# A change to a kernel

A Trainium2 kernel in raw Bass. Each change is traced through the code before it is run; then its result is given, and at the end why.

## The inputs

From the reference program:

~~~python
kernel_name = 'mk_decoder_postln_d1_seqx_r4_80d229'
~~~

The reference program's inputs, by name, type and shape:

~~~text
x: float32 [8, 512, 256]
ctx_1024: float32 [8, 1601, 256]
L0_attn_pos_phases: float32 [4096, 256]
L0_attn_Wpv: float32 [256, 256]
L0_attn_bpv: float32 [256]
L0_attn_Wk: float32 [256, 256]
L0_attn_bk: float32 [256]
L0_attn_Wkv: float32 [256, 256]
L0_attn_bkv: float32 [256]
L0_attn_Wg1: float32 [512, 256]
L0_attn_bg1: float32 [256]
L0_attn_Wg2: float32 [256, 1]
L0_attn_bg2: float32 [1]
L0_attn_Wb1: float32 [256, 128]
L0_attn_bb1: float32 [128]
L0_attn_Wb2: float32 [128, 2]
L0_attn_bb2: float32 [2]
L0_attn_ln_g: float32 [256]
L0_attn_ln_b: float32 [256]
L0_attn_Wo: float32 [256, 256]
L0_attn_bo: float32 [256]
L0_xattn_Wq: float32 [256, 256]
L0_xattn_bq: float32 [256]
L0_xattn_Wk: float32 [256, 256]
L0_xattn_bk: float32 [256]
L0_xattn_Wv: float32 [256, 256]
L0_xattn_bv: float32 [256]
L0_xattn_Wo: float32 [256, 256]
L0_xattn_bo: float32 [256]
L0_ffn_Wr: float32 [256, 8]
L0_ffn_br: float32 [8]
L0_ffn_W1: float32 [8, 256, 1024]
L0_ffn_b1: float32 [8, 1024]
L0_ffn_W2: float32 [8, 1024, 256]
L0_ffn_b2: float32 [8, 256]
~~~

## The kernel

This version passes the check below. Parts that the changes do not touch are left out, as marked.

~~~python
import math
from contextlib import ExitStack
import concourse.bass as bass
from concourse import mybir
P = 128
# ... lines 6 to 11 stand in the diff
class Steps:
    def __init__(self, before):
        self.before, self.n = before, 0
    def next(self):
        self.n += 1
        return self.before + self.n
# ... lines 18 to 21 left out
def decoder_layer(nc, a, out):
    B, L, D = a["x"].shape
    S = a["ctxT"].shape[-1]
    S_REAL = a["S_REAL"]
    H = 16
    DH = D // H
    C = D // P
    TT = L // P
    E = a["W1"].shape[0]
    HID = a["W1"].shape[-1]
    HC = HID // P
# ... lines 33 to 45 left out
    ROUND = 1.5 * 2.0 ** 23
    PI_DOWN = 3.1415925
    EPS = 1e-5
    SCALE = 1.0 / math.sqrt(DH)
    ROOT_D = math.sqrt(D)
    assert C == 2 and TT == 4 and B % 2 == 0 and G == 4 and E == 8
    q_parts = nc.dram_tensor("q_parts", [PARTS, B, D, L], BF16, kind="Internal").ap()
# ... lines 53 to 58 stand in the diff
            return top.enter_context(nc.semaphore(name))
        def tensors(ctx):
            def sb(name, shape, dt=F32):
                return ctx.enter_context(nc.sbuf_tensor(name, shape, dt))
            return sb
        psum = top.enter_context(nc.psum_tensor("psum", [P, 8, 512], F32))
        sb = tensors(top)
        ident = sb("ident", [P, P])
        mean_w = sb("mean_w", [P, P])
        eps_col = sb("eps_col", [P, 1])
# ... lines 69 to 71 left out
        iota8 = sb("iota8", [P, E])
        router_w = sb("router_w", [P, C, E])
# ... lines 74 to 79 stand in the diff
        BB1, BG2, BW_A, BW_B, WG2, WB2 = 16, 17, 18, 19, 20, 22
        BO, XBO, XBV, _ = range(4)
        consts_loaded = sem("consts_loaded")
        N_CONSTS = 0
        consts_made = sem("consts_made")
        ident_zeroed = sem("ident_zeroed")
        derived_ready = sem("derived_ready")
        def wait_alone(eng, *waits):
            for _, n in waits:
                eng.to_reg(n)
            eng.wait_ge(consts_made, 1)
            for s, n in waits:
                eng.wait_ge(s, n)
        with ExitStack() as ctx:
# ... lines 94 to 165 left out
            x2bo_ready, pool_split, q_split, q_stored, x1_stored, y_ready = (
                sem(n) for n in ("x2bo_ready", "pool_split", "q_split", "q_stored", "x1_stored", "y_ready"))
            consts = [
                (cols[:], a["cols"]),
                (rows[:], a["rows"].rearrange("(o n) d -> o n d", o=1).to_broadcast([P, 4, D])),
                (router_w[:], a["Wr"].rearrange("(c p) e -> p c e", p=P)),
# ... lines 172 to 177 stand in the diff
            ] + [(t[:], a[n].rearrange("(c p) d -> p c d", p=P)) for t, n in (
                (wpv, "Wpv"), (wk, "Wk"), (wkv, "Wkv"), (wo, "Wo"), (wq, "xWq"))]
            N_CONSTS = 16 * len(consts)
            DVE_MIX_STEPS = 34
            with nc.Block() as block:
                @block.sync
                def _(sp):
                    for tile, src in consts:
                        sp.dma_start(tile, src).then_inc(consts_loaded, 16)
                    with sp.Fori(0, B // 2) as it:
                        for h in range(2):
                            b = 2 * it + h
                            sp.wait_ge(y_ready, b)
                            for c in range(C):
                                sp.dma_start(xt[:, h, c, 1:L + 1], a["xT"][b, c]).then_inc(xt_loaded[h], 16)
                            sp.dma_start(xin[:, h], a["x"][b].rearrange("(t p) d -> p t d", p=P)) \
                                .then_inc(xt_loaded[h], 16)
                @block.gpsimd
# ... lines 196 to 201 stand in the diff
                    pool.memset(key_cos[:, :, 0:1], 0.0)
                    pool.memset(key_sin[:, :, 0:1], 0.0)
                    for e in range(E):
# ... lines 205 to 235 left out
                def _(pe):
# ... lines 237 to 512 left out
        with ExitStack() as ctx:
# ... lines 514 to 530 left out
            with nc.Block() as block:
                @block.sync
                def _(sp):
                    sp.dma_start(xwk[:], a["xWk"].rearrange("(c p) d -> p c d", p=P)).then_inc(xw_loaded, 16)
                    sp.dma_start(xwv[:], a["xWv"].rearrange("(c p) d -> p c d", p=P)).then_inc(xw_loaded, 16)
                    with sp.Fori(0, B // 2) as it:
                        for h in range(2):
                            sp.wait_ge(v_copied, VJ * (2 * it + h))
                            sp.dma_start(ct[:, h], a["ctxT"][2 * it + h].rearrange("c p s -> p c s")) \
                                .then_inc(ct_loaded[h], 16)
# ... lines 541 to 586 left out
                def _(pool):
# ... lines 588 to 606 left out
                def _(v):
                    v.tensor_scalar(neg_bk[:], cols[:, XBK:XBK + C], -SCALE, None, ALU.mult).then_inc(neg_bk_ready, 1)
                    v.sem_inc(v_copied, VJ)
                    with v.Fori(0, B // 2) as it:
                        for h in range(2):
# ... lines 612 to 617 left out
                            for j in range(VJ):
                                v.wait_ge(vp_ready, VJ * b + j + 1)
                                n = min(2, ST - 2 * j)
                                for i in range(n):
                                    last = v.tensor_tensor(
                                        v_out[:, h, :, 2 * j + i, :],
# ... lines 624 to 633 stand in the diff
            kst = sb("kst", [STACK, 2, GH, S], BF16)
            vst = sb("vst", [P, 2, ST, GH * DH])
            neg_max = sb("neg_max", [P, SCORE_BUFS, 2])
# ... lines 637 to 651 left out
            with nc.Block() as block:
                @block.sync
                def _(sp):
                    with sp.Fori(0, NG // 2) as it:
                        for h in range(2):
                            n = 2 * it + h
                            sp.wait_ge(attn_copied, n)
                            for slot in range(len(Q_SLOTS)):
                                at = slice(slot * DH, (slot + 1) * DH)
                                qd = q_parts[Q_SLOTS[slot]].rearrange("b (g j d) l -> (b g) d j l", g=G, j=GH)[n]
                                kd = k_parts[K_SLOTS[slot]].rearrange("b (g j d) s -> (b g) d j s", g=G, j=GH)[n]
                                sp.dma_start(qst[at, h], qd).then_inc(heads_loaded[h], 16)
# ... lines 664 to 669 stand in the diff
                def copy_group(v, it, h):
# ... lines 671 to 677 left out
                def _(pe):
# ... lines 679 to 752 left out
                def _(act):
                    act.wait_ge(pads_zeroed, 1)
                    act.sem_inc(exp_done, CREDIT)
                    with act.Fori(0, NG // 2) as it:
                        for tile in range(N_TILE):
# ... lines 758 to 763 left out
                            for sub in range(2):
# ... lines 765 to 767 left out
                                for i in range(2):
                                    j = 2 * sub + i
                                    last = act.activation(probs[0:r, pb, j, :], psum[0:r, 2 * sbuf + i, :], ACT.Exp,
                                                          bias=neg_max[0:r, sbuf, i:i + 1], scale=-1.0,
# ... lines 772 to 780 stand in the diff
            at_in = sb("at_in", [P, 2, G, L])
            x1_in = sb("x1_in", [P, 2, TT, D])
            y2 = sb("y2", [P, TT, D])
            stats2 = sb("stats2", [P, TT, 6])
# ... lines 785 to 797 stand in the diff
            w01 = sb("w01", [P, 2, TT])
            wts = sb("wts", [P, TT, E])
            wts_t = sb("wts_t", [E, L])
# ... lines 801 to 812 stand in the diff
                    sp.dma_start(xwo[:], a["xWo"].rearrange("g p d -> p g d")).then_inc(xwo_loaded, 16)
                    with sp.Fori(0, B // 2) as it:
                        for h in range(2):
                            b = 2 * it + h
                            sp.wait_ge(y2_ready, 2 * it)
                            sp.dma_start(at_in[:, h], attn_all.rearrange("(b g) p l -> b p g l", g=G)[b]) \
                                .then_inc(route_loaded[h], 16)
                            sp.dma_start(x1_in[:, h], x1_all[b].rearrange("(t p) d -> p t d", p=P)) \
                                .then_inc(route_loaded[h], 16)
                @block.gpsimd
                def _(pool):
                    with pool.Fori(0, B // 2) as it:
                        for h in range(2):
                            b = 2 * it + h
                            pool.wait_ge(route_loaded[h], 32 * (it + 1))
# ... lines 828 to 835 stand in the diff
                    with pe.Fori(0, B // 2) as it:
                        for h in range(2):
# ... lines 838 to 846 left out
                            pe.wait_ge(x2t_copied, b)
                            pe.wait_ge(x2_ready, b + 1)
# ... lines 849 to 855 stand in the diff
                            for t in range(TT):
                                for k in range(C):
# ... lines 858 to 863 stand in the diff
                                last = pe.transpose(psum[0:E, 5, t * P:(t + 1) * P], wts[:, t, :], ident[:])
                            last.then_inc(wts_t_ready, 1)
                            pe.wait_ge(acc_ready, b)
# ... lines 867 to 872 left out
                def _(act):
                    with act.Fori(0, B // 2) as it:
                        for h in range(2):
                            b = 2 * it + h
                            act.wait_ge(moments2_ready, b + 1)
                            act.activation(rstd2_ln[:], moments2[:, :, 1], ACT.Ln, bias=eps_col[:]).then_inc(act_ln2, 1)
# ... lines 879 to 894 stand in the diff
                            step = Steps(ROUTE_STEPS * b)
                            def wide(t):
                                return t.rearrange("p t d -> p (t d)").rearrange("p (n f) -> p n f", n=2)
                            v.wait_ge(x1bo_ready, b + 1)
                            v.wait_ge(proj_ready, b + 1)
                            v.tensor_tensor(wide(y2[:]), psum[:, 0:2], wide(x1_in[:, h]), ALU.add).then_inc(y2_ready, 1)
                            v.wait_ge(y2_ready, b + 1)
                            for t in range(TT):
                                v.bn_stats(stats2[:, t], y2[:, t]).then_inc(dve_route, 1)
                                s = step.next()
                            wait_alone(v, (dve_route, s))
                            for t in range(TT):
# ... lines 907 to 916 stand in the diff
                            v.tensor_tensor(logits[:], psum[:, 4, 0:TT * E].rearrange("p (t e) -> p t e", t=TT),
                                            router_b[:].rearrange("p (o e) -> p o e", o=1).to_broadcast([P, TT, E]),
                                            ALU.add).then_inc(logits_ready, 1)
                            wait_alone(v, (logits_ready, b + 1))
                            for t in range(TT):
                                v.max(top8[:, t], logits[:, t]).then_inc(dve_route, 1)
# ... lines 923 to 934 left out
                            v.wait_ge(dve_route, s)
                            for i in range(2):
                                v.tensor_tensor(onehot[:, i],
                                                iota8[:].rearrange("p (o e) -> p o e", o=1).to_broadcast([P, TT, E]),
# ... lines 939 to 944 stand in the diff
                            v.wait_ge(dve_route, s)
# ... lines 946 to 1076 stand in the diff
def kernel(**inputs):
    import numpy as np
# ... lines 1079 to 1082 left out
    B, L, D = x.shape
    S = ctx.shape[1]
# ... lines 1085 to 1087 left out
    ctx_p = np.zeros((B, padded, D), ctx.dtype)
    ctx_p[:, :S] = ctx
# ... lines 1090 to 1096 stand in the diff
        "posT": w[m + "pos_phases"][:L].T,
        "cols": _columns(w[m + "bpv"], w[m + "bk"], w[m + "bkv"], w[m + "bg1"], w[m + "ln_g"], w[m + "ln_b"],
# ... lines 1099 to 1116 left out
~~~

## The check

Each version is built for the chip and then run in the instruction-level simulator with its race detector on. The run must end, and the outputs must be finite and agree with the reference within bounds. A version can fail by a data race, a semaphore race, a deadlock, NaN or inf, wrong values, a read of memory that it has not written, or a refusal by the build. The simulator fills memory that was never written with NaN and refuses most reads of bytes that still belong to an earlier tile.

## Change 1, to the kernel above

~~~diff
--- before.py
+++ after.py
@@ -6,6 +6,7 @@
 F32 = mybir.dt.float32
 BF16 = mybir.dt.bfloat16
 U32 = mybir.dt.uint32
+I32 = mybir.dt.int32
 ALU = mybir.AluOpType
 ACT = mybir.ActivationFunctionType
 AX_X = mybir.AxisListType.X
@@ -53,6 +54,16 @@
     k_parts = nc.dram_tensor("k_parts", [PARTS, B, D, S], BF16, kind="Internal").ap()
     v_all = nc.dram_tensor("v_all", [B, G, P, ST * GH * DH], F32, kind="Internal").ap()
     attn_all = nc.dram_tensor("attn_all", [NG, P, L], F32, kind="Internal").ap()
+    ROW = D + 2
+    AT_DEST, AT_WEIGHT = D, D + 1
+    TOKENS = B * L
+    REGION = TOKENS + P
+    NO_DEST = 4 * TOKENS
+    NO_TILE = E * REGION
+    TILES = 2 * TOKENS // P + E
+    xs = nc.dram_tensor("xs", [E * REGION + P, ROW], F32, kind="Internal").ap()
+    y_all = nc.dram_tensor("y_all", [2 * TOKENS, D], F32, kind="Internal").ap()
+    x2_all = nc.dram_tensor("x2_all", [B, L, D], F32, kind="Internal").ap()
     x1_all = nc.dram_tensor("x1_all", [B, L, D], F32, kind="Internal").ap()
     with ExitStack() as top:
         def sem(name):
@@ -74,6 +85,12 @@
         router_b = sb("router_b", [P, E])
         b1_cols = sb("b1_cols", [P, E, HC])
         b2_rows = sb("b2_rows", [E, D])
+        before = sb("before", [P, P])
+        ones = sb("ones", [P, P])
+        dest_ids = sb("dest_ids", [P, 2, B * TT])
+        region_at = sb("region_at", [P, E])
+        own_row = sb("own_row", [P, 1])
+        tile_no = sb("tile_no", [1, TILES + 1])
         def col(i):
             return cols[:, i:i + 1]
         BPV, BK, BKV, BG1, LNG, LNB, BQ, XBK = (2 * i for i in range(8))
@@ -172,6 +189,11 @@
                 (router_b[:], a["br"].rearrange("(o e) -> o e", o=1).to_broadcast([P, E])),
                 (b1_cols[:], a["b1T"]),
                 (b2_rows[:], a["b2"]),
+                (before[:], a["before"]),
+                (dest_ids[:], a["dest_ids"]),
+                (region_at[:], a["region_at"]),
+                (own_row[:], a["own_row"]),
+                (tile_no[:], a["tile_no"]),
                 (wg1[:], a["Wg1"].rearrange("(c p) d -> p c d", p=P)),
                 (wb1[:], a["Wb1"].rearrange("(c p) d -> p c d", p=P)),
                 (pos[:], a["posT"].rearrange("(c p) l -> p c l", p=P)),
@@ -196,6 +218,7 @@
                 def _(pool):
                     pool.memset(ident[:], 0.0).then_inc(ident_zeroed, 1)
                     pool.memset(mean_w[:], 1.0 / D)
+                    pool.memset(ones[:], 1.0)
                     pool.memset(eps_col[:], EPS)
                     pool.memset(half_pi[:], math.pi / 2)
                     pool.memset(xt[:, :, :, 0:1], 0.0)
@@ -624,10 +647,14 @@
                                         psum[:, 4 + j % 4, i * D:(i + 1) * D].rearrange("p (g f) -> p g f", g=G),
                                         rows[:, XBV, :].rearrange("p (g f) -> p g f", g=G), ALU.add)
                                 last.then_inc(v_copied, 1)
+        sb = tensors(top)
+        w1_all = sb("w1_all", [P, E, C, HID])
+        w2_all = sb("w2_all", [P, E, HC, D])
+        ffn_loaded = sem("ffn_loaded")
         with ExitStack() as ctx:
             sb = tensors(ctx)
             SUBS = 2 * ST
-            SCORE_BUFS, P_BUFS = 3, 4
+            SCORE_BUFS, P_BUFS = 3, 3
             N_SUB, N_TILE = 2 * SUBS, 2 * ST
             LAG = 2
             qst = sb("qst", [STACK, 2, GH, L], BF16)
@@ -664,6 +691,11 @@
                                 sp.dma_start(kst[at, h], kd).then_inc(heads_loaded[h], 16)
                             sp.dma_start(vst[:, h].rearrange("p t f -> p (t f)"),
                                          v_all.rearrange("b g p f -> (b g) p f")[n]).then_inc(heads_loaded[h], 16)
+                    with sp.Fori(0, E) as e:
+                        sp.dma_start(w1_all[:, bass.ds(e, 1)].rearrange("p o c h -> p (o c) h"),
+                                     a["W1"][e].rearrange("(c p) h -> p c h", p=P)).then_inc(ffn_loaded, 16)
+                        sp.dma_start(w2_all[:, bass.ds(e, 1)].rearrange("p o c d -> p (o c) d"),
+                                     a["W2"][e].rearrange("(c p) d -> p c d", p=P)).then_inc(ffn_loaded, 16)
                 LOADS = 16 * (2 * len(Q_SLOTS) + 1)
                 def rows_of(t):
                     return P if t < ST - 1 else TAIL
@@ -772,9 +804,8 @@
                                                           accum_out=sums[0:r, pb, j:j + 1])
                                 last.then_inc(exp_done, 1)
         sb = tensors(top)
-        wts_all = sb("wts_all", [P, B * TT, E])
-        x2t_all = sb("x2t_all", [P, C, B * L])
-        acc_all = sb("acc_all", [P, B * TT, D])
+        tile_row = sb("tile_row", [1, TILES + 1], I32)
+        tile_expert = sb("tile_expert", [1, TILES + 1], I32)
         with ExitStack() as ctx:
             sb = tensors(ctx)
             xwo = sb("xwo", [P, G, D])
@@ -785,13 +816,33 @@
             moments2 = sb("moments2", [P, TT, 2])
             rstd2_ln = sb("rstd2_ln", [P, TT])
             rstd2 = sb("rstd2", [P, TT])
-            x2 = sb("x2", [P, TT, D])
+            rows_out = sb("rows_out", [P, 2, 2, TT, ROW])
             x2t = sb("x2t", [P, C, L])
+            x2b = sb("x2b", [P, TT, D])
+            mask = sb("mask", [P, TT, E])
+            slot_at = sb("slot_at", [P, TT + 1, E])
+            slot_of = sb("slot_of", [P, TT, E])
+            slot_own = sb("slot_own", [P, 2, TT, E])
+            slot_f = sb("slot_f", [P, 2 * TT])
+            slot_u = sb("slot_u", [P, 2, 2 * TT], U32)
+            pad_row = sb("pad_row", [P, ROW])
+            pad_f = sb("pad_f", [P, E])
+            pad_u = sb("pad_u", [P, E], U32)
+            n_rows = sb("n_rows", [1, E])
+            n_tiles = sb("n_tiles", [1, E])
+            ends = sb("ends", [1, E])
+            skip = sb("skip", [1, E])
+            past = sb("past", [1, TILES + 1, E])
+            past_skip = sb("past_skip", [1, TILES + 1, E])
+            expert_f = sb("expert_f", [1, TILES + 1])
+            row_f = sb("row_f", [1, TILES + 1])
+            row_g = sb("row_g", [1, TILES + 1])
             logits = sb("logits", [P, TT, E])
             top8 = sb("top8", [P, TT, E])
             top8_at = sb("top8_at", [P, TT, E], U32)
             chosen = sb("chosen", [P, TT, 2])
             onehot = sb("onehot", [P, 2, TT, E])
+            weighted = sb("weighted", [P, 2, TT, E])
             gap = sb("gap", [P, TT])
             egap = sb("egap", [P, TT])
             den = sb("den", [P, TT])
@@ -801,12 +852,17 @@
             xwo_loaded = sem("xwo_loaded")
             route_loaded = (sem("route_loaded0"), sem("route_loaded1"))
             (x1bo_ready, proj_ready, y2_ready, dve_route, moments2_ready, act_ln2, rstd2_ready, x2_ready, x2t_ready,
-             x2t_copied, x2t_kept, logits_z_ready, logits_ready, gap_ready, egap_ready, wts_ready, wts_t_ready,
+             x2t_copied, twin_ready, logits_z_ready, logits_ready, gap_ready, egap_ready, wts_ready, wts_t_ready,
              wts_t_copied, b2_ready, acc_ready) = (sem(n) for n in (
                  "x1bo_ready", "proj_ready", "y2_ready", "dve_route", "moments2_ready", "act_ln2", "rstd2_ready",
-                 "x2_ready", "x2t_ready", "x2t_copied", "x2t_kept", "logits_z_ready", "logits_ready", "gap_ready",
+                 "x2_ready", "x2t_ready", "x2t_copied", "twin_ready", "logits_z_ready", "logits_ready", "gap_ready",
                  "egap_ready", "wts_ready", "wts_t_ready", "wts_t_copied", "b2_ready", "acc_ready"))
-            ROUTE_STEPS = 20
+            ROUTE_STEPS = 28
+            mask_ready, ranks_ready, slots_ready, numbered, pads_made, pads_ready, plan = (sem(n) for n in (
+                "mask_ready", "ranks_ready", "slots_ready", "numbered", "pads_made", "pads_ready", "plan"))
+            scattered = (sem("scattered0"), sem("scattered1"))
+            pads_stored = sem("pads_stored")
+            x2b_stored = sem("x2b_stored")
             with nc.Block() as block:
                 @block.sync
                 def _(sp):
@@ -828,8 +884,24 @@
                             pool.tensor_tensor(x1_in[:, h], x1_in[:, h],
                                                rows[:, XBO:XBO + 1, :].to_broadcast([P, TT, D]), ALU.add) \
                                 .then_inc(x1bo_ready, 1)
-                            wait_alone(pool, (x2t_copied, b + 1))
-                            pool.tensor_copy(x2t_all[:, :, bass.ds(b * L, L)], x2t[:]).then_inc(x2t_kept, 1)
+                            pool.wait_ge(scattered[h], 16 * 2 * TT * it)
+                            pool.tensor_copy(rows_out[:, h, :, :, AT_DEST],
+                                             dest_ids[:, :, bass.ds(b * TT, TT)]).then_inc(numbered, 1)
+                            wait_alone(pool, (numbered, b + 1), (twin_ready, b + 1), (slots_ready, b + 1))
+                            for i in range(2):
+                                for t in range(TT):
+                                    at = i * TT + t
+                                    pool.indirect_dma_start(
+                                        xs, bass.IndirectOffsetOnAxis(slot_u[:, h, at:at + 1], 0),
+                                        rows_out[:, h, i, t, :], None).then_inc(scattered[h], 16)
+                    pool.wait_ge(pads_ready, 1)
+                    for e in range(E):
+                        pool.indirect_dma_start(xs, bass.IndirectOffsetOnAxis(pad_u[:, e:e + 1], 0), pad_row[:], None) \
+                            .then_inc(pads_stored, 16)
+                    pool.dma_start(xs[NO_TILE:NO_TILE + P], pad_row[:]).then_inc(pads_stored, 16)
+                    pool.wait_ge(pads_stored, 16 * (E + 1))
+                    for h in range(2):
+                        pool.wait_ge(scattered[h], 16 * TT * B)
                 @block.tensor
                 def _(pe):
                     pe.wait_ge(xwo_loaded, 16)
@@ -849,7 +921,7 @@
                             for k in range(C):
                                 for t in range(TT):
                                     last = pe.transpose(psum[:, 2 + k, t * P:(t + 1) * P],
-                                                        x2[:, t, k * P:(k + 1) * P], ident[:])
+                                                        rows_out[:, h, 0, t, k * P:(k + 1) * P], ident[:])
                             last.then_inc(x2t_ready, 1)
                             pe.wait_ge(logits_ready, b)
                             pe.wait_ge(x2t_copied, b + 1)
@@ -858,6 +930,12 @@
                                     last = pe.matmul(psum[:, 4, t * E:(t + 1) * E], x2t[:, k, t * P:(t + 1) * P],
                                                      router_w[:, k, :], start=k == 0, stop=k == C - 1)
                             last.then_inc(logits_z_ready, 1)
+                            pe.wait_ge(slots_ready, b)
+                            pe.wait_ge(mask_ready, b + 1)
+                            pe.matmul(psum[:, 4, 64:64 + TT * E], before[:], mask[:].rearrange("p t e -> p (t e)"),
+                                      start=True, stop=True)
+                            pe.matmul(psum[:, 4, 128:128 + TT * E], ones[:], mask[:].rearrange("p t e -> p (t e)"),
+                                      start=True, stop=True).then_inc(ranks_ready, 1)
                             pe.wait_ge(wts_t_copied, b)
                             pe.wait_ge(wts_ready, b + 1)
                             for t in range(TT):
@@ -879,16 +957,26 @@
                             act.wait_ge(act_ln2, b + 1)
                             act.activation(rstd2[:], rstd2_ln[:], ACT.Exp, scale=-0.5).then_inc(rstd2_ready, 1)
                             act.wait_ge(logits_z_ready, b)
-                            act.wait_ge(x2t_kept, b)
                             act.wait_ge(x2t_ready, b + 1)
                             act.activation(x2t[:], psum[:, 2:4], ACT.Copy).then_inc(x2t_copied, 1)
+                            act.wait_ge(scattered[h], 16 * 2 * TT * it)
+                            act.wait_ge(x2_ready, b + 1)
+                            act.activation(rows_out[:, h, 1, :, 0:D], rows_out[:, h, 0, :, 0:D], ACT.Copy) \
+                                .then_inc(twin_ready, 1)
                             act.wait_ge(gap_ready, b + 1)
                             act.activation(egap[:], gap[:], ACT.Exp).then_inc(egap_ready, 1)
                             act.wait_ge(b2_ready, b)
                             act.wait_ge(wts_t_ready, b + 1)
                             act.activation(wts_t[:], psum[0:E, 5], ACT.Copy).then_inc(wts_t_copied, 1)
+                            act.wait_ge(acc_ready, b + 1)
+                            act.dma_start(x2_all[b].rearrange("(t p) d -> p t d", p=P), x2b[:]).then_inc(x2b_stored, 16)
+                    act.wait_ge(x2b_stored, 16 * B)
                 @block.vector
                 def _(v):
+                    v.memset(pad_row[:], 0.0).then_inc(pads_made, 1)
+                    v.tensor_copy(slot_at[:, 0], region_at[:])
+                    v.wait_ge(pads_made, 1)
+                    v.memset(pad_row[:, AT_DEST:AT_DEST + 1], float(NO_DEST)).then_inc(pads_made, 1)
                     with v.Fori(0, B // 2) as it:
                         for h in range(2):
                             b = 2 * it + h
@@ -907,10 +995,11 @@
                                 last = v.bn_aggr(moments2[:, t], stats2[:, t])
                             last.then_inc(moments2_ready, 1)
                             v.wait_ge(x2t_ready, b)
+                            v.wait_ge(scattered[h], 16 * 2 * TT * it)
                             v.wait_ge(moments2_ready, b + 1)
                             v.wait_ge(rstd2_ready, b + 1)
                             for t in range(TT):
-                                last = v.tensor_scalar(x2[:, t], y2[:, t], moments2[:, t, 0:1], rstd2[:, t:t + 1],
+                                last = v.tensor_scalar(rows_out[:, h, 0, t, 0:D], y2[:, t], moments2[:, t, 0:1], rstd2[:, t:t + 1],
                                                        ALU.subtract, ALU.mult)
                             last.then_inc(x2_ready, 1)
                             v.wait_ge(logits_z_ready, b + 1)
@@ -939,6 +1028,8 @@
                                                 chosen[:, :, i:i + 1].to_broadcast([P, TT, E]), ALU.is_equal) \
                                     .then_inc(dve_route, 1)
                                 s2 = step.next()
+                            v.wait_ge(dve_route, s2)
+                            v.tensor_tensor(mask[:], onehot[:, 0], onehot[:, 1], ALU.add).then_inc(mask_ready, 1)
                             v.wait_ge(dve_route, s1)
                             v.reciprocal(w01[:, 0], den[:]).then_inc(dve_route, 1)
                             s = step.next()
@@ -946,131 +1037,253 @@
                             v.tensor_tensor(w01[:, 1], w01[:, 0], egap[:], ALU.mult).then_inc(dve_route, 1)
                             s = step.next()
                             v.wait_ge(dve_route, s)
+                            v.tensor_copy(rows_out[:, h, :, :, AT_WEIGHT], w01[:])
                             for i in range(2):
-                                v.tensor_tensor(onehot[:, i], onehot[:, i],
+                                v.tensor_tensor(weighted[:, i], onehot[:, i],
                                                 w01[:, i].rearrange("p (t o) -> p t o", o=1).to_broadcast([P, TT, E]),
                                                 ALU.mult).then_inc(dve_route, 1)
                                 s = step.next()
                             v.wait_ge(dve_route, s)
-                            v.tensor_tensor(wts[:], onehot[:, 0], onehot[:, 1], ALU.add).then_inc(wts_ready, 1)
-                            v.wait_ge(wts_ready, b + 1)
-                            v.tensor_copy(wts_all[:, bass.ds(b * TT, TT), :], wts[:])
+                            v.tensor_tensor(wts[:], weighted[:, 0], weighted[:, 1], ALU.add).then_inc(wts_ready, 1)
+                            v.wait_ge(ranks_ready, b + 1)
+                            for t in range(TT):
+                                v.tensor_tensor(slot_at[:, t + 1], slot_at[:, t],
+                                                psum[:, 4, 128 + t * E:128 + (t + 1) * E], ALU.add).then_inc(dve_route, 1)
+                                s = step.next()
+                                v.wait_ge(dve_route, s)
+                            v.tensor_tensor(slot_of[:], slot_at[:, 0:TT],
+                                            psum[:, 4, 64:64 + TT * E].rearrange("p (t e) -> p t e", t=TT), ALU.add) \
+                                .then_inc(dve_route, 1)
+                            s = step.next()
+                            v.wait_ge(dve_route, s)
+                            v.tensor_copy(slot_at[:, 0], slot_at[:, TT]).then_inc(dve_route, 1)
+                            step.next()
+                            for i in range(2):
+                                last = v.tensor_tensor(slot_own[:, i], onehot[:, i], slot_of[:], ALU.mult)
+                            last.then_inc(dve_route, 1)
+                            s = step.next()
+                            v.wait_ge(dve_route, s)
+                            v.tensor_reduce(slot_f[:], slot_own[:].rearrange("p i t e -> p (i t) e"), AX_X, ALU.add) \
+                                .then_inc(dve_route, 1)
+                            s = step.next()
+                            v.wait_ge(dve_route, s)
+                            v.tensor_copy(slot_u[:, h], slot_f[:]).then_inc(slots_ready, 1)
                             v.wait_ge(b2_ready, b + 1)
-                            v.tensor_tensor(acc_all[:, bass.ds(b * TT, TT), :].rearrange("p t d -> p (t d)").rearrange("p (n f) -> p n f", n=2), psum[:, 6:8], wide(x2[:]), ALU.add) \
-                                .then_inc(acc_ready, 1)
+                            v.wait_ge(x2b_stored, 16 * b)
+                            v.tensor_tensor(x2b[:],
+                                            psum[:, 6:8].rearrange("p n (t d) -> p (n t) d", t=2),
+                                            rows_out[:, h, 0, :, 0:D], ALU.add).then_inc(acc_ready, 1)
                             assert step.n == ROUTE_STEPS, step.n
+                    plans = Steps(0)
+                    def planned(last):
+                        last.then_inc(plan, 1)
+                        v.wait_ge(plan, plans.next())
+                    planned(v.tensor_tensor(pad_f[:], slot_at[:, 0], own_row[:].to_broadcast([P, E]), ALU.add))
+                    v.tensor_copy(pad_u[:], pad_f[:]).then_inc(pads_ready, 1)
+                    planned(v.tensor_tensor(n_rows[:], slot_at[0:1, 0], region_at[0:1], ALU.subtract))
+                    planned(v.tensor_scalar(n_rows[:], n_rows[:], (P - 1) / 2, 1.0 / P, ALU.add, ALU.mult))
+                    planned(v.tensor_scalar(n_rows[:], n_rows[:], ROUND, None, ALU.add))
+                    planned(v.tensor_scalar(n_tiles[:], n_rows[:], -ROUND, None, ALU.add))
+                    planned(v.tensor_tensor_scan(ends[:], n_tiles[:], n_tiles[:], 0.0, ALU.add, ALU.bypass))
+                    planned(v.tensor_scalar(skip[:], n_tiles[:], -float(P), float(REGION), ALU.mult, ALU.add))
+                    each = [1, TILES + 1, E]
+                    planned(v.tensor_tensor(past[:], ends[:].rearrange("p (o e) -> p o e", o=1).to_broadcast(each),
+                                            tile_no[:].rearrange("p (j o) -> p j o", o=1).to_broadcast(each), ALU.is_le))
+                    planned(v.tensor_tensor(past_skip[:], past[:],
+                                            skip[:].rearrange("p (o e) -> p o e", o=1).to_broadcast(each), ALU.mult))
+                    v.tensor_reduce(expert_f[:], past[:], AX_X, ALU.add)
+                    planned(v.tensor_reduce(row_f[:], past_skip[:], AX_X, ALU.add))
+                    planned(v.scalar_tensor_tensor(row_g[:], tile_no[:], float(P), row_f[:], ALU.mult, ALU.add))
+                    v.tensor_scalar(tile_row[:], row_g[:], float(NO_TILE), None, ALU.min)
+                    v.tensor_scalar(tile_expert[:], expert_f[:], float(E - 1), None, ALU.min)
         with ExitStack() as ctx:
             sb = tensors(ctx)
-            w1 = sb("w1", [P, C, HID])
-            w2 = sb("w2", [P, HC, D])
-            hid = sb("hid", [P, HC, L])
-            wcol = sb("wcol", [P, 2, TT])
-            b1c = sb("b1c", [P, HC])
-            w_loaded, w1_used, hz_ready, h_ready, y_z_ready, y_added, wcol_ready = (sem(n) for n in (
-                "w_loaded", "w1_used", "hz_ready", "h_ready", "y_z_ready", "y_added", "wcol_ready"))
-            b1c_ready = sem("b1c_ready")
+            rows_in = sb("rows_in", [P, 2, ROW])
+            xst = sb("xst", [P, 2, C, P])
+            dest = sb("dest", [P, 2, 1], U32)
+            weight = sb("weight", [P, 2, 1])
+            w1 = sb("w1", [P, 2, C, HID])
+            w2 = sb("w2", [P, 2, HC, D])
+            b1 = sb("b1", [P, 2, HC])
+            hid = sb("hid", [P, 2, HC, P])
+            y_out = sb("y_out", [P, 2, D])
+            rows_loaded = (sem("rows_loaded0"), sem("rows_loaded1"))
+            y_scattered = (sem("y_scattered0"), sem("y_scattered1"))
+            xs_t_ready, xst_copied, w1_ready, w2_ready, mm1_done, h_ready, mm2_done, y_scaled = (sem(n) for n in (
+                "xs_t_ready", "xst_copied", "w1_ready", "w2_ready", "mm1_done", "h_ready", "mm2_done", "y_scaled"))
             with nc.Block() as block:
                 @block.sync
                 def _(sp):
-                    with sp.Fori(0, E) as e:
-                        sp.wait_ge(y_z_ready, e * (B * TT // 2))
-                        sp.dma_start(w1[:], a["W1"][e].rearrange("(c p) h -> p c h", p=P)).then_inc(w_loaded, 16)
-                        sp.dma_start(w2[:], a["W2"][e].rearrange("(c p) d -> p c d", p=P)).then_inc(w_loaded, 16)
+                    def load(j, n, h):
+                        row = sp.value_load(tile_row[0:1, j], min_val=0, max_val=NO_TILE)
+                        sp.dma_start(rows_in[:, h], xs[bass.ds(row, P)]).then_inc(rows_loaded[h], 16)
+                    load(slice(0, 1), 0, 0)
+                    with sp.Fori(0, TILES // 2) as it:
+                        for h in range(2):
+                            n = 2 * it + h + 1
+                            sp.wait_ge(xst_copied, n)
+                            load(bass.ds(n, 1), n, 1 - h)
                 @block.tensor
                 def _(pe):
-                    with pe.Fori(0, E) as e:
-                        wait_alone(pe, (w_loaded, 32 * (e + 1)))
-                        with pe.Fori(0, B) as b:
-                            n = e * B + b
+                    def turn(half, count):
+                        pe.wait_ge(rows_loaded[half], count)
+                        for k in range(C):
+                            last = pe.transpose(psum[:, half, k * P:(k + 1) * P],
+                                                rows_in[:, half, k * P:(k + 1) * P], ident[:])
+                        last.then_inc(xs_t_ready, 1)
+                    turn(0, 16)
+                    with pe.Fori(0, TILES // 2) as it:
+                        for h in range(2):
+                            n = 2 * it + h
+                            pe.wait_ge(xst_copied, n + 2)
+                            turn(1 - h, 16 * (it + 1 + h))
+                            pe.wait_ge(w1_ready, n + 1)
                             for c in range(HC):
-                                if c >= 4:
-                                    pe.wait_ge(h_ready, n * HC + c - 3)
                                 for k in range(C):
-                                    last = pe.matmul(psum[:, c % 4, :], w1[:, k, c * P:(c + 1) * P],
-                                                     x2t_all[:, k, bass.ds(b * L, L)], start=k == 0, stop=k == C - 1)
-                                last.then_inc(hz_ready, 1)
-                            pe.wait_ge(h_ready, n * HC + HC)
-                            for j in range(TT // 2):
-                                pe.wait_ge(y_added, n * (TT // 2) + j - (TT // 2) + 2)
-                                for t in (2 * j, 2 * j + 1):
-                                    for c in range(HC):
-                                        last = pe.matmul(psum[:, 4 + j, (t % 2) * D:(t % 2 + 1) * D],
-                                                         hid[:, c, t * P:(t + 1) * P], w2[:, c, :],
-                                                         start=c == 0, stop=c == HC - 1)
-                                last.then_inc(y_z_ready, 1)
+                                    last = pe.matmul(psum[:, 2 + 2 * h + c // 4, (c % 4) * P:(c % 4 + 1) * P],
+                                                     w1[:, h, k, c * P:(c + 1) * P], xst[:, h, k, :],
+                                                     start=k == 0, stop=k == C - 1)
+                                last.then_inc(mm1_done, 1)
+                            pe.wait_ge(w2_ready, n + 1)
+                            pe.wait_ge(y_scaled, n)
+                            for c in range(HC):
+                                pe.wait_ge(h_ready, HC * n + c + 1)
+                                last = pe.matmul(psum[:, 6 + h, 0:D], hid[:, h, c, :], w2[:, h, c, :],
+                                                 start=c == 0, stop=c == HC - 1)
+                            last.then_inc(mm2_done, 1)
                 @block.scalar
                 def _(act):
-                    with act.Fori(0, E) as e:
-                        act.wait_ge(y_z_ready, e * (B * TT // 2))
-                        act.activation(b1c[:], b1_cols[:, bass.ds(e, 1), :].rearrange("p o c -> p (o c)"), ACT.Copy) \
-                            .then_inc(b1c_ready, 1)
-                        with act.Fori(0, B) as b:
-                            n = e * B + b
-                            act.wait_ge(b1c_ready, e + 1)
-                            act.wait_ge(y_z_ready, n * (TT // 2))
+                    with act.Fori(0, TILES // 2) as it:
+                        for h in range(2):
+                            n = 2 * it + h
+                            if h:
+                                act.wait_ge(mm2_done, n - 1)
+                            else:
+                                act.wait_ge(mm2_done, n)
                             for c in range(HC):
-                                act.wait_ge(hz_ready, n * HC + c + 1)
-                                act.activation(hid[:, c], psum[:, c % 4], ACT.Relu, bias=b1c[:, c:c + 1]) \
-                                    .then_inc(h_ready, 1)
+                                act.wait_ge(mm1_done, HC * n + c + 1)
+                                act.activation(hid[:, h, c], psum[:, 2 + 2 * h + c // 4, (c % 4) * P:(c % 4 + 1) * P],
+                                               ACT.Relu, bias=b1[:, h, c:c + 1]).then_inc(h_ready, 1)
                 @block.gpsimd
                 def _(pool):
-                    pass
+                    with pool.Fori(0, TILES // 2) as it:
+                        for h in range(2):
+                            n = 2 * it + h
+                            wait_alone(pool, (y_scaled, n + 2))
+                            pool.indirect_dma_start(y_all, bass.IndirectOffsetOnAxis(dest[:, h, :], 0), y_out[:, h], None,
+                                                    bounds_check=2 * TOKENS - 1, oob_is_err=False) \
+                                .then_inc(y_scattered[h], 16)
+                    for h in range(2):
+                        pool.wait_ge(y_scattered[h], 16 * TILES // 2)
                 @block.vector
                 def _(v):
-                    v.sem_inc(y_added, 1)
-                    with v.Fori(0, E) as e:
-                        with v.Fori(0, B) as b:
-                            n = e * B + b
-                            v.wait_ge(y_added, n * (TT // 2) + 1)
-                            v.tensor_copy(wcol[:, 0], wts_all[:, bass.ds(b * TT, TT), bass.ds(e, 1)]
-                                          .rearrange("p t o -> p (t o)")).then_inc(wcol_ready, 1)
-                            v.wait_ge(wcol_ready, n + 1)
-                            for j in range(TT // 2):
-                                v.wait_ge(y_z_ready, n * (TT // 2) + j + 1)
-                                for t in (2 * j, 2 * j + 1):
-                                    at = acc_all[:, bass.ds(b * TT + t, 1), :].rearrange("p o d -> p (o d)")
-                                    last = v.scalar_tensor_tensor(
-                                        at, psum[:, 4 + j, (t % 2) * D:(t % 2 + 1) * D],
-                                        wcol[:, 0, t:t + 1], at, ALU.mult, ALU.add)
-                                last.then_inc(y_added, 1)
+                    def weights(j, half):
+                        e = v.value_load(tile_expert[0:1, j], min_val=0, max_val=E - 1)
+                        at = bass.ds(e, 1)
+                        v.tensor_copy(b1[:, half], b1_cols[:, at, :].rearrange("p o c -> p (o c)"))
+                        v.tensor_copy(w1[:, half], w1_all[:, at].rearrange("p o c h -> p (o c) h")).then_inc(w1_ready, 1)
+                        v.tensor_copy(w2[:, half], w2_all[:, at].rearrange("p o c d -> p (o c) d")).then_inc(w2_ready, 1)
+                    def take_rows(half):
+                        v.tensor_copy(dest[:, half], rows_in[:, half, AT_DEST:AT_DEST + 1])
+                        v.tensor_copy(weight[:, half], rows_in[:, half, AT_WEIGHT:AT_WEIGHT + 1])
+                        v.tensor_copy(xst[:, half].rearrange("p c t -> p (c t)"), psum[:, half, 0:C * P]) \
+                            .then_inc(xst_copied, 1)
+                    v.wait_ge(ffn_loaded, 32 * E)
+                    v.sem_inc(y_scaled, 1)
+                    v.sem_inc(xst_copied, 1)
+                    v.wait_ge(xs_t_ready, 1)
+                    take_rows(0)
+                    weights(slice(0, 1), 0)
+                    with v.Fori(0, TILES // 2) as it:
+                        for h in range(2):
+                            n = 2 * it + h
+                            v.wait_ge(y_scattered[1 - h], 16 * (it + h))
+                            v.wait_ge(mm1_done, HC * n)
+                            v.wait_ge(xs_t_ready, n + 2)
+                            take_rows(1 - h)
+                            v.wait_ge(mm2_done, n)
+                            weights(bass.ds(n + 1, 1), 1 - h)
+                            v.wait_ge(y_scattered[h], 16 * it)
+                            v.wait_ge(mm2_done, n + 1)
+                            v.tensor_scalar(y_out[:, h], psum[:, 6 + h, 0:D], weight[:, h], None, ALU.mult) \
+                                .then_inc(y_scaled, 1)
         with ExitStack() as ctx:
             sb = tensors(ctx)
-            NT = B * TT
-            stats3 = sb("stats3", [P, NT, 6])
-            moments3 = sb("moments3", [P, NT, 2])
-            rstd3_ln = sb("rstd3_ln", [P, NT])
-            rstd3 = sb("rstd3", [P, NT])
-            stats3_ready, moments3_ready, act_ln3, rstd3_ready, out_ready, out_stored = (sem(n) for n in (
-                "stats3_ready", "moments3_ready", "act_ln3", "rstd3_ready", "out_ready", "out_stored"))
+            y_in = sb("y_in", [P, 2, 2, TT, D])
+            x2_in = sb("x2_in", [P, 2, TT, D])
+            y_pair = sb("y_pair", [P, TT, D])
+            y3 = sb("y3", [P, 2, TT, D])
+            stats3 = sb("stats3", [P, TT, 6])
+            moments3 = sb("moments3", [P, 2, TT, 2])
+            rstd3_ln = sb("rstd3_ln", [P, TT])
+            rstd3 = sb("rstd3", [P, 2, TT])
+            y_loaded = (sem("y_loaded0"), sem("y_loaded1"))
+            out_stored = (sem("out_stored0"), sem("out_stored1"))
+            pair_ready, y3_ready, stats3_ready, moments3_ready, act_ln3, rstd3_ready, out_ready = (sem(n) for n in (
+                "pair_ready", "y3_ready", "stats3_ready", "moments3_ready", "act_ln3", "rstd3_ready", "out_ready"))
             with nc.Block() as block:
+                @block.sync
+                def _(sp):
+                    with sp.Fori(0, B // 2) as it:
+                        for h in range(2):
+                            b = 2 * it + h
+                            if h:
+                                sp.wait_ge(pair_ready, b - 1)
+                            else:
+                                sp.wait_ge(pair_ready, b)
+                            for i in range(2):
+                                sp.dma_start(y_in[:, h, i],
+                                             y_all.rearrange("(i b t p) d -> i b p t d", i=2, b=B, p=P)[i, b]) \
+                                    .then_inc(y_loaded[h], 16)
+                            sp.wait_ge(y3_ready, b)
+                            sp.dma_start(x2_in[:, h], x2_all[b].rearrange("(t p) d -> p t d", p=P)) \
+                                .then_inc(y_loaded[h], 16)
+                @block.gpsimd
+                def _(pool):
+                    with pool.Fori(0, B // 2) as it:
+                        for h in range(2):
+                            b = 2 * it + h
+                            pool.wait_ge(y3_ready, b + 1)
+                            pool.wait_ge(y_loaded[h], 48 * (it + 1))
+                            pool.tensor_tensor(y_pair[:], y_in[:, h, 0], y_in[:, h, 1], ALU.add).then_inc(pair_ready, 1)
                 @block.vector
                 def _(v):
-                    with v.Fori(0, NT) as t:
-                        v.bn_stats(stats3[:, bass.ds(t, 1), :].rearrange("p o s -> p (o s)"),
-                                   acc_all[:, bass.ds(t, 1), :].rearrange("p o d -> p (o d)")).then_inc(stats3_ready, 1)
-                    v.wait_ge(stats3_ready, NT)
-                    for t in range(NT):
-                        last = v.bn_aggr(moments3[:, t], stats3[:, t])
-                    last.then_inc(moments3_ready, 1)
-                    v.wait_ge(moments3_ready, 1)
-                    v.wait_ge(rstd3_ready, 1)
-                    with v.Fori(0, NT) as t:
-                        at = acc_all[:, bass.ds(t, 1), :].rearrange("p o d -> p (o d)")
-                        v.tensor_scalar(at, at, moments3[:, bass.ds(t, 1), 0:1].rearrange("p o s -> p (o s)"),
-                                        rstd3[:, bass.ds(t, 1)], ALU.subtract, ALU.mult).then_inc(out_ready, 1)
+                    v.sem_inc(y3_ready, 1)
+                    with v.Fori(0, B // 2) as it:
+                        for h in range(2):
+                            b = 2 * it + h
+                            v.wait_ge(out_stored[h], 16 * it)
+                            v.wait_ge(pair_ready, b + 1)
+                            v.tensor_tensor(y3[:, h], x2_in[:, h], y_pair[:], ALU.add) \
+                                .then_inc(y3_ready, 1)
+                            wait_alone(v, (y3_ready, b + 2))
+                            for t in range(TT):
+                                last = v.bn_stats(stats3[:, t], y3[:, h, t])
+                            last.then_inc(stats3_ready, 1)
+                            wait_alone(v, (stats3_ready, b + 1))
+                            for t in range(TT):
+                                last = v.bn_aggr(moments3[:, h, t], stats3[:, t])
+                            last.then_inc(moments3_ready, 1)
+                            v.wait_ge(moments3_ready, b + 1)
+                            v.wait_ge(rstd3_ready, b + 1)
+                            for t in range(TT):
+                                last = v.tensor_scalar(y3[:, h, t], y3[:, h, t], moments3[:, h, t, 0:1],
+                                                       rstd3[:, h, t:t + 1], ALU.subtract, ALU.mult)
+                            last.then_inc(out_ready, 1)
                 @block.scalar
                 def _(act):
-                    act.wait_ge(moments3_ready, 1)
-                    act.activation(rstd3_ln[:], moments3[:, :, 1], ACT.Ln, bias=eps_col[:]).then_inc(act_ln3, 1)
-                    act.wait_ge(act_ln3, 1)
-                    act.activation(rstd3[:], rstd3_ln[:], ACT.Exp, scale=-0.5).then_inc(rstd3_ready, 1)
-                @block.sync
-                def _(sp):
-                    with sp.Fori(0, B) as b:
-                        sp.wait_ge(out_ready, TT * (b + 1))
-                        sp.dma_start(out[b].rearrange("(t p) d -> p t d", p=P),
-                                     acc_all[:, bass.ds(b * TT, TT), :]).then_inc(out_stored, 16)
-                    sp.wait_ge(out_stored, 16 * B)
+                    with act.Fori(0, B // 2) as it:
+                        for h in range(2):
+                            b = 2 * it + h
+                            act.wait_ge(moments3_ready, b + 1)
+                            act.activation(rstd3_ln[:], moments3[:, h, :, 1], ACT.Ln, bias=eps_col[:]).then_inc(act_ln3, 1)
+                            act.wait_ge(act_ln3, b + 1)
+                            act.activation(rstd3[:, h], rstd3_ln[:], ACT.Exp, scale=-0.5).then_inc(rstd3_ready, 1)
+                            act.wait_ge(out_ready, b + 1)
+                            act.dma_start(out[b].rearrange("(t p) d -> p t d", p=P), y3[:, h]) \
+                                .then_inc(out_stored[h], 16)
+                    for h in range(2):
+                        act.wait_ge(out_stored[h], 16 * B // 2)
 def _columns(*vectors):
     import numpy as np
     return np.ascontiguousarray(np.concatenate([v.reshape(-1, P).T for v in vectors], axis=1))
@@ -1090,7 +1303,14 @@
     wo = w[t + "Wo"].reshape(4, 4, D // 16, D)
     wo_p = np.zeros((4, 4, 32, D), wo.dtype)
     wo_p[:, :, :D // 16] = wo
+    E, TT = w[f + "W1"].shape[0], L // P
+    tokens = np.arange(B * L, dtype=np.float32).reshape(B * TT, P).T
     arrays = {
+        "before": np.triu(np.ones((P, P), np.float32), 1),
+        "dest_ids": np.stack([tokens, tokens + B * L], axis=1),
+        "region_at": np.tile(np.arange(E, dtype=np.float32) * (B * L + P), (P, 1)),
+        "own_row": np.arange(P, dtype=np.float32)[:, None],
+        "tile_no": np.arange(2 * B * TT + E + 1, dtype=np.float32)[None],
         "x": x,
         "xT": x.transpose(0, 2, 1).reshape(B, D // P, P, L),
         "ctxT": ctx_p.transpose(0, 2, 1).reshape(B, D // P, P, padded),
~~~

### Trace

1. The hunks in order.
- DRAM tensors `xs`, `y_all`, `x2_all`; SBUF constants `before`, `ones`, `dest_ids`, `region_at`, `own_row`, `tile_no`, with five more loads on `consts_loaded`.
- Attention: resident `w1_all`, `w2_all`, loaded on `ffn_loaded`; `P_BUFS` 4 to 3.
- Routing: `x2` becomes `rows_out[:, h, 0]`; rank matmuls into bank 4; slot arithmetic on VectorE; scatters to `xs` on `scattered[h]`; `x2b` store; tile plan.
- FFN block rewritten over `TILES` gathered tiles: banks 0/1 (transposes), 2 to 5 (first matmul), 6/7 (second).
- Final block rewritten per batch; host arrays added.

2. Constants and attention. `N_CONSTS = 16 * len(consts)` grows with the list. The lines that use `P_BUFS` and `CREDIT` are left out, as are HID and the attention tile sizes, so neither the ring nor the SBUF total can be formed.

3. Step count in routing. Added `step.next()` calls: 4 for `slot_at`, then `slot_of`, the copy to `slot_at[:, 0]`, `slot_own`, `slot_f`: 8. 20 + 8 = 28 = `ROUTE_STEPS`, and each has one increment of `dve_route`.

4. Bank 4 in routing. Do the rank matmuls collide with the logits read? They wait `mask_ready >= b + 1`, which VectorE raises after `logits_ready >= b + 1`. Both are single `start=True, stop=True` groups in columns 64..95 and 128..159; the Trainium skill (PSUM — Partial Sum Buffer) states the second start clears bits only, so the first result stays. Can the logits matmul of b+1 write bank 4 while VectorE reads the ranks of b? It waits `x2t_copied >= b + 2`, which needs `x2_ready >= b + 2`, raised by VectorE after its waits on the `slot_of` step of b. That chain orders it.

5. `rows_out` and `slot_u` reuse. `scattered[h]` gains 16·8 = 128 per trip; Pool, ScalarE and VectorE each wait 128·it before writing half h. The scatter waits `numbered`, `twin_ready`, `slots_ready` at b+1; the weight column is written on VectorE ahead of the instruction that raises `slots_ready`, with awaited steps between. The final wait 16·TT·B = 64B equals 128·B/2. Slots are unique: region start plus running count plus rank.

6. Plan. The initial `v.tensor_copy(slot_at[:, 0], region_at[:])` has no increment, but many awaited VectorE steps lie before its first read. Rounding: (n + 63.5)/128 gives 0.496→0 for n=0, 0.504→1 for n=1, 1.496→1 for n=128, so ceil(n/128). The sum of tiles is at most 2·TOKENS/128 + 8 = TILES. Spare tiles give 128j + 8·REGION − 128·total ≥ `NO_TILE`, clamped to the pad tile, which Pool writes.

7. FFN loads. SP: `load(0)` into half 0, then n = 1 waits `xst_copied >= 1` (the credit) into half 1, n = 2 waits 2, that is `take_rows(0)` done, into half 0. TensorE `turn(1 - h, 16 * (it + 1 + h))`: n=0 waits half 1 at 16, n=1 half 0 at 32; both match.

8. Does the first matmul wait for its operands and its banks? For tile n, `xst_copied >= n + 2` is credit plus n+1 takes, so `xst` of tile n is there; `w1_ready >= n + 1` also covers `b1`. Banks `2 + 2h + c // 4` were last read by ScalarE for tile n−2; TensorE waited `h_ready` for all of tile n−1 before. Across tiles the reuse is ordered.

9. Within one tile, does ScalarE read a bank while TensorE writes it? The old code wrote `psum[:, c % 4, :]`, a whole bank per chunk, with `if c >= 4: pe.wait_ge(h_ready, n * HC + c - 3)`. That wait is removed. The new writer is `pe.matmul(psum[:, 2 + 2 * h + c // 4, (c % 4) * P:(c % 4 + 1) * P], ...)` with `last.then_inc(mm1_done, 1)` after each c. The reader is `act.wait_ge(mm1_done, HC * n + c + 1)` then the Relu on the same slice.
Tile n=0, h=0: c=0 writes bank 2 columns 0..127 and `mm1_done` becomes 1. ScalarE passes `mm2_done >= 0` and `mm1_done >= 1` and reads bank 2, all 128 partitions. TensorE goes on to c=1, 2, 3, columns 128..511 of bank 2, with no wait inside the loop; its first wait on `h_ready` comes after the loop. The old `c >= 4` branch and the two banks per half point to 8, and any HC ≥ 2 gives the overlap. The Trainium skill (PSUM — Partial Sum Buffer) states that a TensorE write and a ScalarE read in one bank and quadrant collide even on disjoint columns, and that guarding is by bank, not by address. No semaphore separates the read of chunk 0 from the writes of chunks 1 to 3. This is a bank conflict on every tile.

10. Rest of the FFN block. Second matmul of n waits `y_scaled >= n`: credit plus n−1 scalings, so tile n−2's read of bank 6+h is done. `dest[:, 1-h]` is rewritten after `y_scattered[1 - h] >= 16 * (it + h)`; n=1 waits 16 on half 0, tile 0's scatter. `weights` waits `mm2_done >= n`. ScalarE at h=0 waits `mm2_done >= n`, tile n−1's second matmul, which does not depend on tile n's Relus: no cycle. `hid` half 1 needs tile n−2 done, given by `n - 1`. Pad rows carry `NO_DEST` = 4·TOKENS, beyond `bounds_check`, and are dropped.

11. Final block. `y3_ready` has credit 1. SP waits `y3_ready >= b` before `x2_in[:, h]`: b−1 additions done, so batch b−2 has been read. Pool waits b+1 before rewriting `y_pair`, batch b−1 consumed. `y_loaded[h]` gets 3·16 = 48 per trip; the next loads on that half wait `pair_ready` past batch b−2. `y3[:, h]` waits `out_stored[h] >= 16 * it`. These counts agree.

12. Weighing. The printed routing lines close, and the unseen `P_BUFS` users and the SBUF total remain open. The one fault the printed lines establish is step 9: ScalarE's Relu read of bank 2 unordered against TensorE's writes to the same bank, present on any schedule from tile 0 of the FFN block. The forecast is a PSUM bank conflict reported as a data race.

Verdict before the run: it fails with a data race (chance of passing: 17 in 100).

### Result

The version failed with a data race.

~~~text
PsumBankConflict: PSUM bank conflict (core 0): Activation READ(psum) and the earlier PE WRITE(psum) both use PSUM bank 2, partitions 0-31, and nothing orders them: the earlier instruction is PE instruction #4404 and engine Activation is only synchronized with PE instructions through #4398.
Prior Instruction I-3812 :  PE Matmult out=[dt.float32@psum_set+1408:[[4096, 128], [1, 128]]] in=[dt.float32@xst_set+128:[[512, 128], [1, 128]], dt.float32@w1_set+1408:[[4096, 128], [1, 128]]] start_tensor_calc=False stop_tensor_calc=True tile_size=(128, 128) tile_position=(0, 0)  update:S[mm1_done]++1
Current Instruction I-3937 : ACT Activation wait:S[mm1_done]>=R[Activation_tmp_3934] out=[dt.float32@hid_set:[[2048, 128], [1, 128]]] in=[dt.float32@psum_set+1024:[[4096, 128], [1, 128]], dt.float32@b1_set:[[16, 128], [1, 1]], 1, 0] func=ActivationFunctionType.Relu  update:S[h_ready]++1
~~~

## Trying a fix

Step 9 found this fault. The Relu at `psum_set+1024` is chunk 0; PE #4404 at `psum_set+1408` is chunk 3, both in bank 2. PE #4398 is as far as ScalarE's wait reaches. The wait must cover all four chunks of the bank.

~~~diff
--- before.py
+++ after.py
@@ -1162,5 +1162,5 @@
                                 act.wait_ge(mm2_done, n)
                             for c in range(HC):
-                                act.wait_ge(mm1_done, HC * n + c + 1)
+                                act.wait_ge(mm1_done, HC * n + 4 * (c // 4) + 4)
                                 act.activation(hid[:, h, c], psum[:, 2 + 2 * h + c // 4, (c % 4) * P:(c % 4 + 1) * P],
                                                ACT.Relu, bias=b1[:, h, c:c + 1]).then_inc(h_ready, 1)
~~~

The row step 16 of `b1_set` is 2·HC, so HC is 8 and the targets are 8n + 4 and 8n + 8, both reachable before TensorE waits on `h_ready`. Reads of one bank then meet writes only to the other, and the next tile uses the other pair. No space or count changes. The remaining risk is a fault hidden in the later FFN lines, the indirect scatter or the final block; the trace's counts there agree. Chance of passing: 80 in 100.

The patched version passed the check.

The run confirms the cause and the bank-wide wait in the simulator; the patched version was not run on a chip. The patch cures the fault. It gives up only the overlap of a bank's early Relus with its later writes. In the forecast, "writes only to the other" is too narrow: the second matmul writes bank 6 + h while ScalarE still reads the second bank. Raising `mm1_done` once per full bank, with its waits rescaled, would also do. The forecast's "must cover all four chunks" is too strict: TensorE could instead wait on `h_ready` for each Relu before it writes the next chunk of that bank.

## Why change 1 failed

The rule is in the Trainium skill (PSUM — Partial Sum Buffer): two engines in one bank and quadrant collide even on disjoint columns. Before the change, each chunk had a whole bank, `psum[:, c % 4, :]`, reused only after `h_ready, n * HC + c - 3`. A chip could be harmed too: where the two accesses overlap in time, the run ends with error status 1004 and colliding reads return wrong data.

The trace in hindsight. Step 9 decided it and holds. Step 2 overlooks that one line using `CREDIT`, `act.sem_inc(exp_done, CREDIT)`, is printed, though its value is not. It also lists HID as left out, but `HID = a["W1"].shape[-1]` is printed, and the input list gives `L0_ffn_W1` as [8, 256, 1024]. Step 9 inferred HC = 8 from the old `c >= 4` branch and the two banks per half; the message settles it, since `hid` has 2048 = 2·8·128 elements per partition. Step 2 left `P_BUFS` = 3 and the SBUF total open: the build accepted the kernel, the run reached the FFN block, and the patched version keeps both and passes, which holds for the simulator only. The trace named no second fault, and the run showed none.

To carry over. When a change packs several matmul outputs into column slices of one PSUM bank, check that each read is ordered against every write to that bank in the same 32-partition quadrants, not only the write to its own slice. Either the reader's wait covers the write, or the write waits for the read.
